# A change to a kernel

A Trainium2 kernel in raw Bass. Each change is traced through the code before it is run; then its result is given, and at the end why.

## The inputs

From the reference program:

~~~python
kernel_name = 'mk_decoder_postln_d1_seqx_r8_faa8b7'
~~~

The reference program's inputs, by name, type and shape:

~~~text
x: float32 [8, 256, 128]
ctx_1024: float32 [8, 256, 128]
L0_attn_ln_w: float32 [128]
L0_attn_ln_b: float32 [128]
L0_attn_W_in: float32 [128, 580]
L0_attn_dt_bias: float32 [4]
L0_attn_A_log: float32 [4]
L0_attn_D: float32 [4]
L0_attn_rms_w: float32 [256]
L0_attn_W_out: float32 [256, 128]
L0_xattn_Wq: float32 [128, 128]
L0_xattn_bq: float32 [128]
L0_xattn_Wk: float32 [128, 128]
L0_xattn_bk: float32 [128]
L0_xattn_Wv: float32 [128, 128]
L0_xattn_bv: float32 [128]
L0_xattn_Wo: float32 [128, 128]
L0_xattn_bo: float32 [128]
L0_ffn_gate_kernel: float32 [128, 8]
L0_ffn_w0: float32 [8, 128, 512]
L0_ffn_w1: float32 [8, 128, 512]
L0_ffn_wo: float32 [8, 512, 128]
~~~

## The kernel

This version passes the check below. Parts that the changes do not touch are left out, as marked.

~~~python
from contextlib import ExitStack
import itertools
import numpy as np
import concourse.bass as bass
from concourse import mybir
F32 = mybir.dt.float32
F32R = mybir.dt.float32r
I32 = mybir.dt.int32
U32 = mybir.dt.uint32
BF16 = mybir.dt.bfloat16
ACT = mybir.ActivationFunctionType
ALU = mybir.AluOpType
AX_X = mybir.AxisListType.X
P = 128
B = 8
S = 256
D = 128
NT = B * S // P
TPS = S // P
DI = 256
NS = 32
NH = 4
# ... lines 23 to 26 left out
AH = 16
# ... lines 28 to 32 left out
PAIRS_B = AH // 2
NPAIR = PAIRS_B * B
LEAD = 13
NE = 8
FF = 512
FC = FF // P
BANK = 512
TOPK = 2
T = B * S
# ... lines 42 to 50 stand in the diff
W_HEAD, W_REST, W_OUT, W_ALL = 0, 2 * FF, 4 * FF, 6 * FF
W_RING = NT * D // FF
PIECES = 3 * NE
XG, AHEAD = 8, 4
XT, TURNED_AHEAD, DOWN_LAG, HS = 3, 2, 3, 3
SCALE = 1.0 / float(np.sqrt(np.float32(HD)))
LEADS_IN = 33
# ... lines 58 to 63 left out
FIRST_STEP = -LEADS_IN - 10
SPLIT_LAG, ROWS_LAG = 0, 3
COLUMN_HALVES = (slice(0, P // 2), slice(P // 2, P))
def columns(*widths):
    ends = list(itertools.accumulate(widths))
    return [slice(e - w, e) for e, w in zip(ends, widths)], ends[-1]
# ... lines 70 to 77 stand in the diff
        self.engine, self.reached = engine, {}
    def wait_ge(self, sem, value):
        if self.reached.get(id(sem), 0) < value:
            self.engine.wait_ge(sem, value)
            self.reached[id(sem)] = value
class Own:
    def __init__(self, queue, sem):
        self.queue, self.sem, self.n = queue, sem, 0
    def step(self, instruction):
        instruction.then_inc(self.sem, 1)
        self.n += 1
    def settle(self):
        self.queue.wait_ge(self.sem, self.n)
class Bank:
    def __init__(self, queue):
        self.queue, self.sem, self.value = queue, None, 0
    def freed_at(self, sem, value):
        self.sem, self.value = sem, value
    def wait(self):
        if self.sem is not None:
            self.queue.wait_ge(self.sem, self.value)
def tile_step(t):
    return FIRST_PACE * min(t, FIRST_TILES) + PACE * max(t - FIRST_TILES, 0) - LEADS_IN
def mixer_step(n):
    for stage, lag in LAGS:
        for b in range(B):
            if n == tile_step(TPS * b + TPS - 1) + lag:
                yield stage, b
                if stage == "query":
                    yield "load_keys", b
    for stage, lag in TILE_LAGS:
        for t in range(NT):
            if n == tile_step(t) + lag:
                yield stage, t
# ... lines 112 to 125 stand in the diff
    (whole("out_project"), 6),
    (whole("turn_heads"), 5),
    (half("divide", 1), 3),
    (half("divide", 0), 2),
# ... lines 130 to 139 stand in the diff
    for i in range(NT + 1):
        if i < NT:
            yield "turn_normed", i
        if i >= 1:
            yield "project", i - 1
        if i % 2 == 1:
            yield "turn_context", i // 2
        elif i >= 2:
            yield "keys_values", i // 2 - 1
# ... lines 149 to 156 left out
def expert_halves():
    for i in range(SLOT_TILES + DOWN_LAG):
        first, second = [], []
        if i + AHEAD < SLOT_TILES:
            first.append(("load_tile", i + AHEAD))
        if i < SLOT_TILES:
            first.append(("up", i))
        if i >= DOWN_LAG:
            second.append(("down", i - DOWN_LAG))
        if i + TURNED_AHEAD < SLOT_TILES:
            second.append(("turn_x2", i + TURNED_AHEAD))
        if 1 <= i <= SLOT_TILES:
            second.append(("turn_hidden", i - 1))
# ... lines 170 to 193 stand in the diff
            yield "scores", exps, maxima
        if exps is not None:
            yield "exps", exps
        if maxima is not None:
            yield "maxima", maxima
        for stage, lag in (("split_maxima", SPLIT_LAG), ("maxima_out", ROWS_LAG)):
            b, late = divmod(n + LEAD + 1 - lag, PAIRS_B)
            if not late and 1 <= b <= B:
                yield stage, b - 1
        weighed = quad - 1
        if 0 <= weighed < NPAIR // 2:
            yield "weigh", weighed, odd
            if odd and weighed % GR == GR // 2 - 1:
                yield "evacuate", weighed // GR, 0
        yield from after_attention(n)
        yield from mixer_step(n)
        if n == LAST_MIXER + 4:
            for i in range(W_RING):
                yield "load_weights", i
        elif n >= LAST_MIXER + 6 and piece < PIECES:
            yield "split_weights", piece
            if W_RING <= piece + 2 < PIECES:
# ... lines 216 to 226 stand in the diff
USED, SELECTED, ADDRESSED = 6, 7, 8
RANKED, ADDRESSES = 5, 6
SIGNALS = (
    "consts_g steps_pe steps_v steps_a own_v "
    "var var_in rstd xn xn_t hT proj_mm proj dts rot ctx_t cT kv_mm split_hi split_lo valsb "
    "bc_t bcT score_mm score diff fall xdt skip xdec decay mat state_mm state off_mm "
    "y_mm y_sum y_gated sq yT_t yT rms_in rms out_mm r1 ln1_var ln1_in ln1 x1 x1_t x1T "
    "q_mm max_mm nmax nm_split nm_t nm_out exp_mm probs av_mm av_lo av_hi x1b heads_t o_norm o_t oT wo_mm "
    "r2 ln2_var ln2_in ln2 x2 x2_t x2T rows_x2 gate_mm logit ge topped chosen compared rank_mm counted w_hi w_lo "
# ... lines 236 to 243 left out
def build(nc, A, out):
    ctx = ExitStack()
    with ctx:
        def sb(name, shape, dt=F32):
            return ctx.enter_context(nc.sbuf_tensor(name, shape, dt))
        psum = ctx.enter_context(nc.psum_tensor("banks", [P, 8, BANK], F32))
        def bank(n, k=1):
            return psum[:, n, :] if k == 1 else psum[:, n:n + k, :].rearrange("p k n -> p (k n)")
        s = {name: ctx.enter_context(nc.semaphore(f"s_{name}")) for name in SIGNALS}
        a = {name: ctx.enter_context(nc.semaphore(f"a_{name}")) for name in ARRIVALS}
        TE, V, C, G = nc.tensor, nc.vector, nc.scalar, nc.gpsimd
        EXPS, MAXIMA, AV, MISC, Y_SUMS, MIX = bank(0, 2), bank(2, 2), bank(4), bank(5), bank(6), bank(7)
        first, kv, rest = sb("first", [P, N_FIRST]), sb("kv", [P, N_KV]), sb("rest", [P, N_REST])
        ident, w_in, dt_bias = first[:, IDENT], first[:, W_IN], first[:, DT_BIAS]
        wk, wv, bv = kv[:, W_K], kv[:, W_V], kv[:, B_V]
        causal, after, before = rest[:, CAUSAL], rest[:, BELOW], rest[:, ABOVE]
# ... lines 260 to 292 left out
        count = sb("count", [P, NE])
        picked = sb("picked", [P, TOPK, TPS, NE])
        rows = sb("rows", [P, 2, TOPK, TPS, ROW])
        zeros = sb("zeros", [P, ROW])
        base_e = sb("base_e", [P, TPS])
        gap = sb("gap", [P, TPS])
        gap_e = sb("gap_e", [P, TPS])
# ... lines 300 to 305 stand in the diff
        tile_at = sb("tile_at", [1, 2, SLOT_TILES], U32)
        clear_at = sb("clear_at", [P, NE], U32)
        scatter_u = sb("scatter_u", [P, SLOT_TILES], U32)
        mixer = ExitStack()
        def msb(name, shape, dt=F32):
# ... lines 311 to 365 left out
        x1b = cT[:, 0, :].rearrange("p (k d) -> p k d", k=TPS)
        w_raw = work.rearrange("p (r n) -> p r n", n=FF)
        y_slot, y_half = x1[:, 0:Y_RING, :], x1[:, Y_RING:Y_RING + 2, :]
        to_slots = x1[:, Y_RING + 2, 0:SLOT_TILES]
# ... lines 370 to 392 left out
        INIT = 16 * 3
        MAX_ROWS = 16
        def sums_turned(t):
            return (AV, MISC)[t]
        def second_slot(n):
            return n - LEAD > LAST_MIXER and (n - LEAD - LAST_MIXER) % 2 == 1
        def maxima_of(n):
            return bank(6, 2) if second_slot(n) else MAXIMA
# ... lines 401 to 416 stand in the diff
        def all_scattered(q):
            for r in range(Y_RING):
                q.wait_ge(a[f"y_out{r}"], 16 * len(range(r, SLOT_TILES, Y_RING)))
        def sync_program():
            q, SY = Queue(nc.sync), nc.sync
# ... lines 422 to 430 left out
            SY.dma_start(rest[:, :], A["rest"]).then_inc(a["w_rest"], 16)
            q.wait_ge(s["consts_g"], ZO_SET)
            for i, dram in enumerate((q_dram, k_dram)):
                SY.dma_start(dram.rearrange("b p c q -> p c b q")[:, 3],
                             zo[:, i, :].unsqueeze(1).to_broadcast([P, B, S])).then_inc(a["init_dram"], 16)
            q.wait_ge(s["consts_g"], ZEROS_SET)
            SY.dma_start(slots_dram[0:P, :], zeros[:, :]).then_inc(a["init_dram"], 16)
            def keys_values(b):
                slot = b % 2
                head, rest = (split_qk[:, slot, i, :].bitcast(F32) for i in range(2))
# ... lines 441 to 443 left out
                SY.dma_start(k_dram[b, :, 1, :], rest).then_inc(a[f"kw{slot}"], 16)
            def query(b):
                slot = b % 2
                head, rest = (split_qk[:, slot, i, :].bitcast(F32) for i in range(2))
                q.wait_ge(s["split_hi"], B + b + 1)
                q.wait_ge(s["split_lo"], B + b + 1)
                SY.dma_start(q_dram[b, :, 0:2, :], head.unsqueeze(1).to_broadcast([P, 2, S])).then_inc(a[f"qw{slot}"], 16)
                SY.dma_start(q_dram[b, :, 2, :], rest).then_inc(a[f"qw{slot}"], 16)
            def load_keys(b):
                r = b % RING
                q.wait_ge(a[f"kw{b % 2}"], 32 * (b // 2 + 1))
                q.wait_ge(a["init_dram"], INIT)
                q.wait_ge(s["exp_mm"], PAIRS_B * (b - RING + 1))
# ... lines 457 to 459 left out
            def load_queries(b):
                r = b % RING
                q.wait_ge(a[f"qw{b % 2}"], 32 * (b // 2 + 1))
                q.wait_ge(a["init_dram"], INIT)
                q.wait_ge(s["exp_mm"], PAIRS_B * (b - RING + 1))
# ... lines 465 to 467 left out
            def maxima_out(b):
                r = b % RING
                q.wait_ge(s["nm_out"], b + 1)
                q.wait_ge(s["nmax"], PAIRS_B * (b + 1))
                SY.dma_start(queries[3:P:16, r, :, :].bitcast(F32), nm_rows[:, :].bitcast(F32)).then_inc(a[f"mr{r}"], 16)
            def sums():
                q.wait_ge(s["steps_a"], CS_SET)
                SY.dma_start(cs_dram, cs_rows[:, :]).then_inc(a["cs_out"], 16)
            def load_sums(t):
                if t < TURNED_SUMS:
                    return
                q.wait_ge(a["cs_out"], 16)
                q.wait_ge(s["decay"], t - 3)
# ... lines 481 to 487 stand in the diff
                    at = SY.value_load(clear_at[0:1, e:e + 1], min_val=0, max_val=SLOT_ROWS - P)
                    SY.dma_start(slots_dram[bass.ds(at, P), :], zeros[:, :]).then_inc(a["init_dram"], 16)
# ... lines 490 to 499 stand in the diff
            def load_weights(n):
                e, i = divmod(n, 3)
                r = n % W_RING
                q.wait_ge(s["x1"], NT)
                q.wait_ge(s["q_mm"], B)
                q.wait_ge(a["qw0"], 32 * B // 2)
                q.wait_ge(a["qw1"], 32 * B // 2)
# ... lines 507 to 512 left out
            stages = dict(keys_values=keys_values, query=query, load_keys=load_keys, load_queries=load_queries,
                          maxima_out=maxima_out, load_weights=load_weights, sums=sums, load_sums=load_sums,
                          place_tiles=place_tiles, load_tile=load_tile)
# ... lines 516 to 528 left out
        def tensor_program():
            q = Queue(nc.tensor)
            misc, mix_bank = Bank(q), Bank(q)
            misc.freed_at(s["fall"], TURNED_SUMS)
            def turn_normed(t):
# ... lines 534 to 537 left out
                TE.transpose(bank(slot)[:, 0:P], xn[:, t, :], ident).then_inc(s["xn_t"], 1)
# ... lines 539 to 552 left out
            def keys_values(b):
# ... lines 554 to 557 left out
                TE.matmul(bank(7)[:, 0:S], wk[:, :], cT[:, slot, :], start=True, stop=True).then_inc(s["kv_mm"], 1)
# ... lines 559 to 570 left out
            def sums():
                q.wait_ge(s["steps_v"], A_READY)
                q.wait_ge(s["valsb"], NT)
                q.wait_ge(s["split_lo"], B)
                a_flat = a_raw[:, :, :].rearrange("p t h -> p (t h)")
                TE.matmul(bank(6)[0:NT * NH, 0:P], a_flat, causal, start=True, stop=True)
                TE.matmul(bank(7)[:, 0:NT * NH], after, a_flat, start=True, stop=True).then_inc(s["steps_pe"], 1)
                q.wait_ge(s["steps_a"], CS_SET)
                TE.transpose(bank(6)[:, P:P + NT * NH], cs_rows[:, :], ident[0:NT * NH, 0:NT * NH]).then_inc(s["steps_pe"], 1)
# ... lines 580 to 665 left out
            def scores(n, later):
                if later is not None:
# ... lines 668 to 672 left out
                    if second_slot(later):
                        q.wait_ge(s["y_sum"], NT)
                        mix_bank.wait()
# ... lines 676 to 680 left out
                for k in range(TPS):
                    for i in range(2):
                        last = k == TPS - 1 and i == 1
                        if n is not None:
                            m = exponent(n, k, i)
                            if last:
                                m.then_inc(s["exp_mm"], 1)
# ... lines 688 to 691 left out
            def maxima_out(b):
                q.wait_ge(s["nm_split"], 2 * (b + 1))
                misc.wait()
# ... lines 695 to 699 left out
            def weigh(quad, k):
                b, r = divmod(quad, GR)
                if k == 0:
                    q.wait_ge(s["probs"], 2 * quad + 2)
                    q.wait_ge(s["steps_v"], AV_ZERO)
# ... lines 705 to 712 left out
            def divide(b, half):
                q.wait_ge(s["av_lo"], b + 1)
                q.wait_ge(s["av_hi"], b + 1)
                misc.wait()
# ... lines 717 to 720 left out
            def turn_heads(b):
                q.wait_ge(s["o_norm"], TPS * b + 2)
                misc.wait()
# ... lines 724 to 727 left out
            def out_project(b):
                misc.wait()
# ... lines 730 to 734 left out
            def split_x2(b):
                q.wait_ge(s["x2"], TPS * b + 2)
                misc.wait()
# ... lines 738 to 741 left out
            def gate_top(b):
                misc.wait()
# ... lines 744 to 750 left out
            def rank_chosen(b):
                q.wait_ge(s["chosen"], b + 1)
                q.wait_ge(s["consts_g"], ROUTE_CONSTS)
                misc.wait()
# ... lines 755 to 758 left out
                for t in range(TPS):
                    m = TE.matmul(MISC[:, TPS * NE:(TPS + 1) * NE], ones_b[:, :], chosen[:, t, :],
                                  start=t == 0, stop=t == TPS - 1)
                m.then_inc(s["rank_mm"], 1)
                misc.freed_at(s["counted"], b + 1)
            def rank_tiles(part):
                q.wait_ge(s["steps_v"], 3 * part + USED)
                q.wait_ge(s["consts_g"], ROUTE_CONSTS)
                if part == 0:
                    q.wait_ge(s["nmax"], NPAIR)
# ... lines 769 to 777 stand in the diff
                q.wait_ge(a[f"g{i % XG}"], 16 * (i // XG + 1))
                q.wait_ge(s["nmax"], NPAIR)
                q.wait_ge(s["xT_lo"], i - 1)
                q.wait_ge(s["y_add"], i - 2 * TURNED_AHEAD - 1)
                TE.transpose(shared(i)[1], xg[:, i % XG, 0:D], ident).then_inc(s["xg_t"], 1)
            expert_at = {}
            def expert_of(i):
                q.wait_ge(s["steps_v"], tile_ready(i))
                expert_at[i] = TE.value_load(tile_at[0:1, 0, i:i + 1], min_val=0, max_val=(NE - 1) * W_ALL)
            def up(i):
# ... lines 788 to 791 left out
                if i == 1:
                    q.wait_ge(s["probs"], NPAIR)
                for n, (xh, c) in enumerate(((0, W_HEAD), (0, W_REST), (1, W_HEAD))):
# ... lines 795 to 797 left out
                    if n == 1 and i + 1 < SLOT_TILES:
                        expert_of(i + 1)
                m.then_inc(s["up_mm"], 1)
            def turn_hidden(i):
                slot = i % 2
# ... lines 803 to 809 stand in the diff
            def down(i):
                slot = i % HS
                yb, _ = shared(i)
                q.wait_ge(s["hsT_hi"], i + 1)
                q.wait_ge(s["hsT_lo"], i + 1)
                q.wait_ge(s["xT_lo"], min(i + 2 * TURNED_AHEAD + 1, SLOT_TILES))
# ... lines 816 to 828 left out
            middle = dict(mix_matrix=mix_matrix, mix=mix, turn_mixed=turn_mixed, mix_project=mix_project,
                          turn_x1=turn_x1, query=query, scores=scores, maxima_out=maxima_out, weigh=weigh,
                          divide=divide, turn_heads=turn_heads, out_project=out_project, split_x2=split_x2,
                          gate_top=gate_top, rank_chosen=rank_chosen, rank_tiles=rank_tiles, place_tiles=place_tiles,
# ... lines 833 to 836 left out
        def vector_program():
            q = Queue(nc.vector)
            own = Own(q, s["own_v"])
            def norm_inputs(g):
# ... lines 841 to 850 left out
                for t in tt:
                    V.tensor_scalar(xn[:, t, :], x_in[:, t, :], mv[:, t, 0:1], rstd[:, t:t + 1],
                                    ALU.subtract, ALU.mult).then_inc(s["xn"], 1)
            def project(t):
# ... lines 855 to 857 left out
                V.tensor_tensor(dts[:, t, :], pb[:, DZ:DIN], dt_bias[:, :], ALU.add).then_inc(s["dts"], 1)
            def keys_values(b):
                slot = b % 2
                q.wait_ge(s["split_hi"], b + 1)
                V.scalar_tensor_tensor(split_qk[:, slot, 1, :], bank(7)[:, 0:S], kv[:, B_K],
                                       split_qk[:, slot, 0, :].bitcast(F32), ALU.add, ALU.subtract).then_inc(s["split_lo"], 1)
                q.wait_ge(s["kv_mm"], 2 * b + 2)
                q.wait_ge(s["consts_g"], VALS_ONES)
                for k in range(TPS):
                    V.tensor_tensor(
                        vals[:, TPS * b + k, :, 0:HD], bank(6)[:, S + k * P:S + (k + 1) * P].rearrange("p (h d) -> p h d", d=HD),
                        bv[:, :].rearrange("p (h d) -> p h d", d=HD), ALU.add).then_inc(s["valsb"], 1)
            def rotate(b):
# ... lines 871 to 880 left out
                V.tensor_tensor(rot[:, :, tt, 0:ROPE], rot[:, :, tt, 0:ROPE], rsc[:, :, :, :], ALU.add).then_inc(s["rot"], 1)
            def softplus():
                q.wait_ge(s["dts"], NT)
                V.scalar_tensor_tensor(sp_d[:, :], dts_flat, -1.0, dts_flat, ALU.mult, ALU.min).then_inc(s["steps_v"], 1)
# ... lines 885 to 899 left out
                V.scalar_tensor_tensor(dts_flat, dts_flat, 0.0, sp_l[:, :], ALU.max, ALU.add).then_inc(s["steps_v"], 1)
                q.wait_ge(s["steps_a"], NEG_A_EXP)
                q.wait_ge(s["steps_v"], DT_READY)
                V.scalar_tensor_tensor(a_raw[:, :, :], dts[:, :, :], -1.0, neg_a[:, :].unsqueeze(1).to_broadcast([P, NT, NH]),
                                       ALU.mult, ALU.mult).then_inc(s["steps_v"], 1)
# ... lines 905 to 917 left out
            def mix(t):
                b, k = divmod(t, TPS)
                bb, ring = b % 2, t % 4
                add = skip[:, ring].rearrange("p h c -> p (h c)")
                q.wait_ge(s["y_mm"], t + 1)
                if k == 1:
# ... lines 924 to 932 left out
                    add = yoff[:, :]
# ... lines 934 to 970 left out
            def split_maxima(b):
                raw = nm[:, b % 2].rearrange("p k (j r) -> p k j r", r=GR)
                q.wait_ge(s["nmax"], PAIRS_B * (b + 1))
# ... lines 974 to 976 left out
                V.tensor_tensor(nm_parts[:, :, :, 1, :], raw, nm_parts[:, :, :, 0, :].bitcast(F32), ALU.subtract).then_inc(s["nm_split"], 1)
            def evacuate(b, half):
                if half:
                    q.wait_ge(s["av_mm"], GR * (b + 1))
                    q.wait_ge(s["heads_t"], TPS * b)
                    q.wait_ge(a["init_dram"], INIT)
                    V.tensor_copy(avT[:, BANK:], AV).then_inc(s["av_hi"], 1)
            def divide(b, half):
# ... lines 985 to 993 left out
            def out_project(b):
                q.wait_ge(s["wo_mm"], b + 1)
                q.wait_ge(s["x1b"], b + 1)
                q.wait_ge(s["x2"], TPS * b)
                V.tensor_tensor(r2.rearrange("p k d -> p (k d)"), MISC[:, 0:S], x1b.rearrange("p k d -> p (k d)"),
                                ALU.add).then_inc(s["r2"], 1)
# ... lines 1000 to 1005 left out
            def x2_norm(b):
                q.wait_ge(s["ln2"], b + 1)
                q.wait_ge(s["r1"], TPS * (b + 1))
                for k in range(TPS):
                    V.tensor_scalar(x2[:, TPS * b + k, :], r2[:, k, :], mv2[:, k, 0:1], rs2[:, k:k + 1],
                                    ALU.subtract, ALU.mult).then_inc(s["x2"], 1)
            def gate_top(b):
                q.wait_ge(s["gate_mm"], b + 1)
                V.tensor_copy(logit[:, :, :].rearrange("p t e -> p (t e)"), MISC[:, 0:TPS * NE]).then_inc(s["logit"], 1)
# ... lines 1015 to 1021 left out
            def choose(b):
# ... lines 1023 to 1030 left out
                V.tensor_tensor(chosen[:, :, :], choice[:, 0], choice[:, 1], ALU.add).then_inc(s["chosen"], 1)
            def rank_chosen(b):
# ... lines 1033 to 1039 left out
                q.wait_ge(s["consts_g"], ROUTE_CONSTS)
                q.wait_ge(s["counted"], b)
# ... lines 1042 to 1051 left out
                q.wait_ge(a[f"slots{b % 2}"], 16 * TOPK * TPS * (b // 2))
                own.step(V.tensor_reduce(places, picked[:, :, :, :].rearrange("p k t e -> p (k t) e"), AX_X, ALU.add))
                own.step(V.tensor_copy(row[:, 0, :, ROW_WEIGHT], share))
                own.step(V.tensor_tensor(row[:, 1, :, ROW_WEIGHT], gap_e[:, :], share, ALU.mult))
                own.step(V.scalar_tensor_tensor(row[:, :, :, ROW_CODE].rearrange("p k t -> p (k t)"), placed[:, 0:TOPK * TPS], 0.0,
                                                codes[:, b], ALU.mult, ALU.add))
                own.settle()
                own.step(V.tensor_copy(place_u[:, b % 2], places))
# ... lines 1060 to 1081 stand in the diff
                ranks, tiles_of = tile_sums(part)[0], TILE_GROUPS[part]
                n = tiles_of.stop - tiles_of.start
# ... lines 1084 to 1095 stand in the diff
            def up(i):
                slot = i % 2
                q.wait_ge(s["sil"], i + 1)
                q.wait_ge(s["turn_mm"], i - 1)
                V.tensor_tensor(hid[:, slot, :], sil[:, slot, :], up_bank(i, 1), ALU.mult).then_inc(s["hid"], 1)
            def turn_hidden(i):
# ... lines 1102 to 1104 left out
                V.tensor_tensor(hsT[:, i % HS, 1, :], hidden_bank(i), hsT[:, i % HS, 0, :].bitcast(F32),
                                ALU.subtract).then_inc(s["hsT_lo"], 1)
            def turn_x2(i):
                q.wait_ge(s["xT_hi"], i + 1)
                q.wait_ge(s["up_mm"], i - XT + 1)
                V.tensor_tensor(xT[:, i % XT, 1, :], shared(i)[1],
                                xT[:, i % XT, 0, :].bitcast(F32), ALU.subtract).then_inc(s["xT_lo"], 1)
# ... lines 1112 to 1114 left out
            def down(i):
                q.wait_ge(s["y_half"], i + 1)
                q.wait_ge(a[f"y_out{i % Y_RING}"], 16 * (i // Y_RING))
                V.scalar_tensor_tensor(y_slot[:, i % Y_RING, :], shared(i)[0][:, 0:D], xg[:, i % XG, ROW_WEIGHT:ROW], y_half[:, i % 2, :],
                                       ALU.mult, ALU.add).then_inc(s["y_add"], 1)
            V.memset(one[:, :], 1.0).then_inc(s["steps_v"], 1)
# ... lines 1121 to 1125 left out
            middle = dict(mix_matrix=mix_matrix, mix=mix, mix_residual=mix_residual, mix_norm=mix_norm,
                          query=query, maxima=maxima, split_maxima=split_maxima, evacuate=evacuate,
                          divide=divide, out_project=out_project, x2_norm=x2_norm, gate_top=gate_top, choose=choose,
                          rank_chosen=rank_chosen, count_tiles=count_tiles,
                          rank_tiles=rank_tiles, place_tiles=place_tiles,
# ... lines 1131 to 1146 left out
            for t in range(END_TILES[3], END_TILES[4]):
                V.tensor_scalar(x2[:, t, :], x2[:, t, :], mv[:, t, 0:1], rstd[:, t:t + 1],
                                ALU.subtract, ALU.mult).then_inc(s["out_dve"], 1)
        def scalar_program():
# ... lines 1151 to 1161 left out
            def project(t):
                q.wait_ge(s["proj_mm"], t + 1)
                C.activation(proj[:, t, :], bank(2 + 2 * (t % 2), 2)[:, 0:DZ], ACT.Silu).then_inc(s["proj"], 1)
            def turn_context(b):
                q.wait_ge(s["ctx_t"], b + 1)
                q.wait_ge(s["kv_mm"], 2 * (b - 1))
                C.activation(cT[:, b % 2, :], bank(6)[:, 0:S], ACT.Identity).then_inc(s["cT"], 1)
            def keys_values(b):
# ... lines 1170 to 1173 left out
                C.activation(split_qk[:, slot, 0, :], bank(7)[:, 0:S], ACT.Identity, bias=kv[:, B_K]).then_inc(s["split_hi"], 1)
            def softplus():
                C.preload_act_table_set("natural_log_exp_and_others")
                q.wait_ge(s["steps_v"], SP_IN)
                q.wait_ge(s["steps_v"], ONE_SET)
# ... lines 1179 to 1183 left out
            def turn_bc(g):
                q.wait_ge(s["bc_t"], g + 1)
                C.activation(bcT[:, g].rearrange("p i l -> p (i l)"), bank(g)[:, 0:2 * P], ACT.Identity).then_inc(s["bcT"], 1)
            def sums():
                q.wait_ge(s["steps_pe"], SUMS_MM)
                C.activation(cs_rows[:, :], bank(6)[0:NT * NH, 0:P], ACT.Identity).then_inc(s["steps_a"], 1)
                C.activation(dec[:, :, :].rearrange("p t h -> p (t h)"), bank(7)[:, 0:NT * NH], ACT.Exp).then_inc(s["steps_a"], 1)
# ... lines 1191 to 1247 left out
            def evacuate(b, half):
# ... lines 1249 to 1253 left out
            def turn_heads(b):
# ... lines 1255 to 1257 left out
            def split_x2(b):
# ... lines 1259 to 1275 left out
            def silu_table():
# ... lines 1277 to 1301 left out
            middle = dict(mix_exps=mix_exps, mix_matrix=mix_matrix, mix_square=mix_square, turn_mixed=turn_mixed, turn_x1=turn_x1, query=query, maxima_out=maxima_out, exps=exps, evacuate=evacuate,
                          turn_heads=turn_heads, split_x2=split_x2, split_weights=split_weights, silu_table=silu_table,
# ... lines 1304 to 1317 left out
        def pool_program():
# ... lines 1319 to 1332 left out
            def mask_decays(t):
# ... lines 1334 to 1338 left out
                G.tensor_tensor(wide, wide, cs[:, t, :].unsqueeze(2).to_broadcast([P, NH, P]), ALU.subtract).then_inc(s["diff"], 1)
            def scale_inputs(t):
# ... lines 1341 to 1343 left out
                q.wait_ge(s["steps_v"], DT_READY)
                q.wait_ge(s["y_mm"], t - 3)
                q.wait_ge(s["xdec"], (t - 4) // TPS + 1)
                G.tensor_tensor(xdt[:, r], xs, dts[:, t, :].unsqueeze(2).to_broadcast([P, NH, HP]), ALU.mult).then_inc(s["xdt"], 1)
                q.wait_ge(s["y_sum"], t - 3)
                G.tensor_tensor(skip[:, r], xs, d_skip[:, :].unsqueeze(2).to_broadcast([P, NH, HP]), ALU.mult).then_inc(s["skip"], 1)
# ... lines 1350 to 1355 left out
            def mix(t):
                b, k = divmod(t, TPS)
                q.wait_ge(s["y_sum"], t + 1)
                G.tensor_tensor(y[:, b % 2, k, :], y[:, b % 2, k, :], proj[:, t, 0:DI], ALU.mult).then_inc(s["y_gated"], 1)
            def turn_mixed(b):
                bb = b % 2
                q.wait_ge(s["sq"], TPS * (b + 1))
                G.tensor_scalar(ss[:, bb, :], ss[:, bb, :], 1.0, DI * 1e-6, ALU.mult, ALU.add).then_inc(s["rms_in"], 1)
                q.wait_ge(s["rms_in"], b + 1)
                q.wait_ge(s["r1"], TPS * (b - 1))
                G.tensor_tensor(rms[:, bb, :], ss[:, bb, :], minus_half[:, 0:TPS], ALU.pow).then_inc(s["rms"], 1)
            def mix_residual(b):
                bb = b % 2
                q.wait_ge(s["ln1_var"], TPS * (b + 1))
                G.tensor_scalar(mv1[:, bb, :, 1], mv1[:, bb, :, 1], 1.0, 0.25 * 1e-5, ALU.mult, ALU.add).then_inc(s["ln1_in"], 1)
                q.wait_ge(s["ln1_in"], b + 1)
                q.wait_ge(s["x1"], TPS * (b - 1))
                G.tensor_tensor(rs1[:, bb, :], mv1[:, bb, :, 1], minus_half[:, 0:TPS], ALU.pow).then_inc(s["ln1"], 1)
            def out_project(b):
                q.wait_ge(s["ln2_var"], TPS * (b + 1))
                G.tensor_scalar(mv2[:, :, 1], mv2[:, :, 1], 1.0, 1e-5, ALU.mult, ALU.add).then_inc(s["ln2_in"], 1)
                q.wait_ge(s["ln2_in"], b + 1)
                q.wait_ge(s["x2"], TPS * b)
                G.tensor_tensor(rs2[:, :], mv2[:, :, 1], minus_half[:, 0:TPS], ALU.pow).then_inc(s["ln2"], 1)
            def evacuate(b, half):
# ... lines 1381 to 1384 left out
                G.tensor_tensor(x1b, x1[:, TPS * b:TPS * b + TPS, :],
                                bo[:, :].unsqueeze(1).to_broadcast([P, TPS, D]), ALU.add).then_inc(s["x1b"], 1)
            def choose(b):
                q.wait_ge(s["topped"], TPS * (b + 1))
                q.wait_ge(s["counted"], b)
                q.wait_ge(s["consts_g"], E_SET)
                G.tensor_tensor(gap[:, :], top[:, :, 1], top[:, :, 0], ALU.subtract).then_inc(s["ge"], 1)
                q.wait_ge(s["ge"], 2 * b + 1)
                G.tensor_tensor(gap_e[:, :], base_e[:, :], gap[:, :], ALU.pow).then_inc(s["ge"], 1)
# ... lines 1394 to 1396 left out
                for i in range(TOPK * TPS):
                    k, t = divmod(i, TPS)
                    G.tensor_scalar(choice[:, k, t], iota[:, 0:NE], topi[:, t, k:k + 1], None, ALU.is_equal).then_inc(s["compared"], 1)
                q.wait_ge(s["compared"], TOPK * TPS * (b + 1))
                G.tensor_tensor(chosen[:, :, :], choice[:, 0], choice[:, 1], ALU.add).then_inc(s["chosen"], 1)
            def place_chosen(b):
                q.wait_ge(s["counted"], b + 1)
# ... lines 1404 to 1407 left out
            def split_weights(n):
                e, i = divmod(n, 3)
                raw = w_raw[:, n % W_RING, :]
                if i < 2:
                    head, rest = (w_split[:, e, c + i * FF:c + (i + 1) * FF] for c in (W_HEAD, W_REST))
                else:
                    raw = raw.rearrange("p (c d) -> p c d", c=FC)
                    head, rest = (w_split[:, e, W_OUT:].rearrange("p (c h d) -> p c h d", c=FC, h=2)[:, :, h, :] for h in range(2))
                q.wait_ge(s["w_hi"], n + 1)
                G.tensor_tensor(rest, raw, head.bitcast(F32), ALU.subtract).then_inc(s["w_lo"], 1)
# ... lines 1418 to 1422 left out
            G.memset(minus_half[:, :], -0.5).then_inc(s["consts_g"], 1)
            G.memset(zo[:, 0, :], 0.0).then_inc(s["consts_g"], 1)
            G.memset(zo[:, 1, :], 1.0).then_inc(s["consts_g"], 1)
            G.memset(base_e[:, :], float(np.exp(1.0))).then_inc(s["consts_g"], 1)
            G.memset(zeros[:, :], 0.0).then_inc(s["consts_g"], 1)
            G.memset(vals[:, :, :, HD:HD + 1], 1.0).then_inc(s["consts_g"], 1)
            for stage, *at in front_order():
                if stage == "norm_inputs":
                    norm_inputs(*at)
# ... lines 1432 to 1437 stand in the diff
            middle = dict(mask_decays=mask_decays, scale_inputs=scale_inputs, mix=mix, turn_mixed=turn_mixed,
                          mix_residual=mix_residual, evacuate=evacuate, out_project=out_project, choose=choose, place_chosen=place_chosen,
                          split_weights=split_weights, down=down)
            for stage, *at in middle_order():
                if stage in middle:
                    middle[stage](*at)
            for g, tt in end_groups():
                q.wait_ge(s["end_var"], tt.stop)
                G.tensor_scalar(rs_u[:, tt], mv[:, tt, 1], 1.0, 1e-5, ALU.mult, ALU.add).then_inc(s["end_in"], 1)
# ... lines 1447 to 1453 left out
                G.tensor_tensor(rs_u[:, tt], mv[:, tt, 0], rstd[:, tt], ALU.mult).then_inc(s["end_scaled"], 1)
                q.wait_ge(s["end_scaled"], g + 1)
                G.tensor_scalar(rs_u[:, tt], rs_u[:, tt], -1.0, None, ALU.mult).then_inc(s["end_ln"], 1)
# ... lines 1457 to 1461 left out
def shape_constants():
    i = np.arange(P)[:, None]
    j = np.arange(P)[None, :]
    n = np.arange(TOPK * TPS)
    row_of = T * (n // TPS) + TPS * np.arange(B)[:, None] + n % TPS
# ... lines 1467 to 1472 stand in the diff
    ang = np.arange(S, dtype=np.float32)[:, None] * inv[None, :]
    cos, sin = np.cos(ang).astype(np.float32), np.sin(ang).astype(np.float32)
    cos = np.repeat(cos, 2, 1)
    sin = np.stack([-sin, sin], -1).reshape(S, ROPE)
    rope = [np.repeat(t.reshape(TPS, P, 1, ROPE), 2, 2).transpose(1, 0, 2, 3).reshape(P, -1) for t in (cos, sin)]
# ... lines 1478 to 1508 left out
~~~

## The check

Each version is built for the chip and then run in the instruction-level simulator with its race detector on. The run must end, and the outputs must be finite and agree with the reference within bounds. A version can fail by a data race, a semaphore race, a deadlock, NaN or inf, wrong values, a read of memory that it has not written, or a refusal by the build. The simulator fills memory that was never written with NaN and refuses most reads of bytes that still belong to an earlier tile. The race detector takes semaphore waits and drains, with what follows from them, as order. Queue order serves between TensorE's matmuls and transposes, except in the row-tile case below; on another engine it does not order a compute instruction's write after an earlier compute instruction's read, whatever the distance. It also counts as data races, when nothing orders them, two engines on one PSUM bank and 32-partition quadrant, reads included; two matmuls from different row tiles of one tiling mode into one bank and quadrant; and two Pool instructions in which different Q7 cores both read or both write the same 16 partitions, the cores being counted from each operand's start partition. A wait on an engine's compute instruction covers its earlier compute instructions. Most reads of SBUF or PSUM bytes last written under another tensor's name are refused, padding included.

## Change 1, to the kernel above

~~~diff
--- before.py
+++ after.py
@@ -42,9 +42,11 @@
 SLOT_TILES = TOPK * T // P + NE - 1
 LT = T // P
 PAIRS = T * TOPK
-FULL_BATCHES = 5
-FULL_TILES = -(-(FULL_BATCHES * S * TOPK - NE * (P - 1)) // P)
-TILE_GROUPS = (slice(0, FULL_TILES), slice(FULL_TILES, SLOT_TILES))
+FULL_BATCHES = (5, 7)
+FULL_TILES = [-(-(b * S * TOPK - NE * (P - 1)) // P) for b in FULL_BATCHES]
+LAST_PART = len(FULL_BATCHES)
+PART_BATCHES = (*FULL_BATCHES, B)
+TILE_GROUPS = [slice(t, u) for t, u in zip([0, *FULL_TILES], [*FULL_TILES, SLOT_TILES])]
 ROW, ROW_CODE, ROW_WEIGHT = D + 2, D, D + 1
 EXPERT_ROWS = T + P
 SLOT_ROWS = P + NE * EXPERT_ROWS
@@ -70,8 +72,8 @@
 (IDENT, W_IN, LN_W, LN_B, DT_BIAS), N_FIRST = columns(P, DIN, 1, 1, NH)
 (W_K, W_V, B_Q, B_K, B_V), N_KV = columns(D, D, 1, 1, D)
 (ROPE_CS, W_O_MIX, A_LOG), N_MIX = columns(2 * TPS * 2 * ROPE, 2 * D, NH)
-(CAUSAL, BELOW, ABOVE, EXPERT_OFFSET, W_Q, W_O, B_O, D_SKIP, RMS_W, GATE, MASK, CODES, SPARE, IOTA, ROW_BASE), N_REST = columns(
-    P, P, P, 1, D, D, D, NH, 2, NE, NE, B * TOPK * TPS, SLOT_TILES, SLOT_TILES, 1)
+(CAUSAL, BELOW, ABOVE, EXPERT_OFFSET, W_Q, W_O, B_O, D_SKIP, RMS_W, GATE, MASK, CODES, SPARE, IOTA, ROW_BASE, FULL_BASE), N_REST = columns(
+    P, P, P, 1, D, D, D, NH, 2, NE, NE, B * TOPK * TPS, SLOT_TILES, SLOT_TILES, 1, 1)
 Y_RING = 6
 class Queue:
     def __init__(self, engine):
@@ -112,14 +114,14 @@
 def after_attention(n):
     for (stage, lag), sooner in zip(AFTER, SOONER):
         for b in range(B):
-            if n == PAIRS_B * (b + 1) + 1 + (sooner if b >= CHOSEN_BY_POOL else lag):
+            if n == PAIRS_B * (b + 1) + 1 + (sooner if b >= SOON_FROM else lag):
                 yield from stage(b)
 def whole(name):
     return lambda b: ((name, b),)
 def half(name, part):
     return lambda b: ((name, b, part),)
 AFTER = (
-    (lambda b: (("rank_chosen", b), ("place_chosen", b)), 15),
+    (lambda b: (("rank_chosen", b), ("place_chosen", b)), 13),
     (lambda b: (("gate_top", b), ("choose", b)), 9),
     (whole("split_x2"), 8),
     (whole("x2_norm"), 7),
@@ -130,10 +132,29 @@
     (half("evacuate", 1), 0),
 )
 SOONER = (10, 9, 7, 6, 5, 4, 3, 2, 0)
-CHOSEN_BY_POOL = B - 2
-LAST_AFTER = 16
-COUNTED = (PAIRS_B * FULL_BATCHES + 1 + 15, PAIRS_B * B + 1 + 10)
-EXPERTS_FROM = NPAIR
+SOON_FROM = B - 2
+CHOSEN_BY_POOL = B - 1
+COUNTED = PAIRS_B * FULL_BATCHES[0] + 1 + 13
+END_HALVES = {
+    0: (("silu_table",), ("weigh", NPAIR // 2 - 1, 0), ("split_x2", B - 2)),
+    1: (("weigh", NPAIR // 2 - 1, 1), ("evacuate", B - 1, 0), ("evacuate", B - 1, 1)),
+    2: (("gate_top", B - 2), ("choose", B - 2)),
+    4: (("divide", B - 1, 0),),
+    5: (("rank_chosen", B - 2), ("place_chosen", B - 2)),
+    6: (("divide", B - 1, 1),),
+    7: (("count_tiles", 1),),
+    8: (("turn_heads", B - 1),),
+    9: (("rank_tiles", 1),),
+    10: (("out_project", B - 1),),
+    11: (("place_tiles", 1),),
+    12: (("x2_norm", B - 1),),
+    14: (("split_x2", B - 1),),
+    16: (("gate_top", B - 1), ("choose", B - 1)),
+    18: (("rank_chosen", B - 1), ("place_chosen", B - 1)),
+    20: (("count_tiles", 2),),
+    21: (("rank_tiles", 2),),
+    22: (("place_tiles", 2),),
+}
 LAST_MIXER = tile_step(NT - 1) + LAGS[0][1]
 def front_order():
     yield "norm_inputs", 0
@@ -170,24 +191,20 @@
         yield first
         yield second
 def tiles_step(n):
-    for part, counted in enumerate(COUNTED):
-        for stage, lag in (("count_tiles", 1), ("rank_tiles", 2), ("place_tiles", 3)):
-            if n == counted + lag:
-                yield stage, part
-    if n == EXPERTS_FROM - 4:
+    for stage, lag in (("count_tiles", 1), ("rank_tiles", 2), ("place_tiles", 3)):
+        if n == COUNTED + lag:
+            yield stage, 0
+    if n == NPAIR - 4:
         for i in range(AHEAD):
             yield "load_tile", i
-    if n == EXPERTS_FROM - 2:
+    if n == NPAIR - 2:
         for i in range(TURNED_AHEAD):
             yield "turn_x2", i
         yield "expert_of", 0
 def middle_order():
-    halves = expert_halves()
     piece = 0
-    for n in range(FIRST_STEP, NPAIR + 1 + LAST_AFTER):
+    for n in range(FIRST_STEP, NPAIR):
         quad, odd = divmod(n, 2)
-        if n == EXPERTS_FROM:
-            yield "silu_table",
         exps = n if 0 <= n < NPAIR else None
         maxima = n + LEAD if 0 <= n + LEAD < NPAIR else None
         if exps is not None or maxima is not None:
@@ -216,11 +233,10 @@
                 yield "load_weights", piece + 2
             piece += 1
         yield from tiles_step(n)
-        if n >= EXPERTS_FROM:
-            yield from next(halves)
-    for rest in halves:
-        yield from rest
-HALF_SET, ZO_SET, E_SET, ZEROS_SET, VALS_ONES, ROUTE_CONSTS, W_OUT_SET = 1, 3, 4, 5, 6, 9, 11
+    for h, half_tile in enumerate(expert_halves()):
+        yield from END_HALVES.get(h, ())
+        yield from half_tile
+HALF_SET, ZO_SET, E_SET, ZEROS_SET, VALS_ONES, ROUTE_CONSTS, W_OUT_SET = 1, 3, 4, 5, 6, 10, 12
 ONE_SET, SP_IN, DT_READY, A_READY, AV_ZERO = 1, 2, 3, 4, 5
 SP_EXP, SP_LN, NEG_A_EXP, CS_SET, DEC_SET = 1, 2, 3, 4, 7
 SUMS_MM, CS_T = 1, 2
@@ -300,6 +316,7 @@
         place_u = sb("place_u", [P, 2, TOPK * TPS], U32)
         of_row = sb("of_row", [P, NE])
         rows_of = sb("rows_of", [P, 1])
+        used_s = sb("used_s", [P, 1])
         used_b = sb("used_b", [P, 1], BF16)
         in_full = sb("in_full", [P, 1])
         slot_tile = sb("slot_tile", [P, 1])
@@ -401,16 +418,17 @@
         def up_bank(i, j):
             return bank(2 * ((i + 1) % 2) + j)
         def hidden_bank(i):
-            return bank(4) if i < FULL_TILES else bank(4 + i % 2)
+            return bank(4) if i < FULL_TILES[-1] else bank(4 + i % 2)
         def tile_sums(part):
             sums = bank(2) if part == 0 else MISC
             at = sums[0:1, P:P + 2 * P].rearrange("p (i c) -> p i c", i=2)[:, :, 0:len(range(SLOT_TILES)[TILE_GROUPS[part]])]
             return sums[:, 0:1], at
         def tile_counts(part):
-            sums = bank(2) if part == 0 else MISC
-            return sums[:, 2 * NE:3 * NE], sums[:, NE:NE + 1]
+            if part:
+                return count[:, :], used_s[:, :]
+            return bank(2)[:, 2 * NE:3 * NE], bank(2)[:, NE:NE + 1]
         def tile_ready(i):
-            return 3 * (i >= FULL_TILES) + ADDRESSED
+            return 3 * sum(i >= n for n in FULL_TILES) + ADDRESSED
         def shared(i):
             y, turned = bank(6 + i % 2)[:, 0:2 * D], bank(6 + i % 2)[:, 2 * D:3 * D]
             return y, turned
@@ -481,7 +499,7 @@
                 src = cs_dram[NH * t:NH * (t + 1)].rearrange("(o h) l -> o (h l)", o=1).to_broadcast([P, NH * P])
                 SY.dma_start(cs_wide[:, t % 4].rearrange("p h l -> p (h l)"), src).then_inc(a[f"cs{t % 4}"], 16)
             def place_tiles(part):
-                if part == 0:
+                if part < LAST_PART:
                     return
                 q.wait_ge(s["steps_v"], 3 * part + USED)
                 for e in range(NE):
@@ -490,10 +508,10 @@
             def load_tile(i):
                 q.wait_ge(s["steps_v"], tile_ready(i))
                 for r in range(2):
-                    batches = range(r, FULL_BATCHES if i < FULL_TILES else B, 2)
+                    batches = range(r, PART_BATCHES[sum(i >= n for n in FULL_TILES)], 2)
                     q.wait_ge(a[f"slots{r}"], 16 * len(batches) * TOPK * TPS)
-                q.wait_ge(a["init_dram"], INIT + 16 * NE * (i >= FULL_TILES))
-                q.wait_ge(s["exp_mm"], PAIRS_B * (FULL_BATCHES + 1))
+                q.wait_ge(a["init_dram"], INIT + 16 * NE * (i >= FULL_TILES[-1]))
+                q.wait_ge(s["exp_mm"], PAIRS_B * (FULL_BATCHES[0] + 1))
                 q.wait_ge(s["y_add"], i - XG + 1)
                 at = SY.value_load(tile_at[0:1, 1, i:i + 1], min_val=0, max_val=SLOT_ROWS - P)
                 SY.dma_start(xg[:, i % XG, :], slots_dram[bass.ds(at, P), :]).then_inc(a[f"g{i % XG}"], 16)
@@ -769,9 +787,14 @@
                 else:
                     misc.wait()
                 TE.matmul(tile_sums(part)[0], before_b[:, :], used_b[:, :], start=True, stop=True).then_inc(s["steps_pe"], 1)
+                if part:
+                    misc.freed_at(s["steps_v"], 3 * part + SELECTED)
             def place_tiles(part):
                 at, tiles_of = tile_sums(part)[1], TILE_GROUPS[part]
                 q.wait_ge(s["steps_v"], 3 * part + SELECTED)
+                if part:
+                    misc.wait()
+                    misc.freed_at(s["steps_v"], 3 * part + ADDRESSED)
                 TE.matmul(at[:, 0, :], rest[:, EXPERT_OFFSET], to_slots[:, tiles_of], start=True, stop=True)
                 TE.matmul(at[:, 1, :], rest[:, ROW_BASE], to_slots[:, tiles_of], start=True, stop=True).then_inc(s["steps_pe"], 1)
             def turn_x2(i):
@@ -803,7 +826,7 @@
                 q.wait_ge(s["hid"], i + 1)
                 q.wait_ge(s["av_lo"], B)
                 q.wait_ge(s["av_hi"], B)
-                q.wait_ge(s["hsT_lo"], i if i < FULL_TILES else i - 1)
+                q.wait_ge(s["hsT_lo"], i if i < FULL_TILES[-1] else i - 1)
                 for c in range(FC):
                     m = TE.transpose(hidden_bank(i)[:, c * P:(c + 1) * P], hid[:, slot, c * P:(c + 1) * P], ident)
                 m.then_inc(s["turn_mm"], 1)
@@ -1060,22 +1083,19 @@
                 own.settle()
                 V.tensor_tensor(count[:, :], count[:, :], total, ALU.add).then_inc(s["counted"], 1)
             def count_tiles(part):
-                if part == 0:
-                    q.wait_ge(s["counted"], FULL_BATCHES)
-                else:
-                    q.wait_ge(s["counted"], B)
+                q.wait_ge(s["counted"], PART_BATCHES[part])
+                if part == LAST_PART:
                     own.step(V.tensor_copy(clear_at[:, :], count[:, :]))
                 counts, used = tile_counts(part)
-                own.step(V.tensor_copy(counts, count[:, :]))
+                if part == 0:
+                    own.step(V.tensor_copy(counts, count[:, :]))
                 own.settle()
                 own.step(V.tensor_tensor(of_row[:, :], of_expert, counts, ALU.mult))
                 own.settle()
                 own.step(V.tensor_reduce(rows_of[:, :], of_row[:, :], AX_X, ALU.add))
                 own.settle()
-                if part == 0:
-                    own.step(V.tensor_scalar(used, rows_of[:, :], 1.0 - P, rest[:, ROW_BASE], ALU.add, ALU.is_gt))
-                else:
-                    own.step(V.tensor_scalar(used, rows_of[:, :], rest[:, ROW_BASE], in_full[:, :], ALU.is_gt, ALU.subtract))
+                first_row = rest[:, ROW_BASE if part == LAST_PART else FULL_BASE]
+                own.step(V.tensor_scalar(used, rows_of[:, :], first_row, in_full[:, :], ALU.is_gt, ALU.subtract))
                 own.settle()
                 V.tensor_copy(used_b[:, :], used).then_inc(s["steps_v"], 1)
             def rank_tiles(part):
@@ -1084,12 +1104,12 @@
                 q.wait_ge(s["steps_pe"], 2 * part + RANKED)
                 own.step(V.tensor_copy(slot_tile[:, :], ranks))
                 own.settle()
-                q.wait_ge(s["x1b"], FULL_BATCHES)
+                q.wait_ge(s["x1b"], FULL_BATCHES[0])
                 V.scalar_tensor_tensor(to_slots[:, tiles_of], iota[:, 0:n], slot_tile[:, :],
                                        tile_counts(part)[1].to_broadcast([P, n]), ALU.is_equal, ALU.mult).then_inc(s["steps_v"], 1)
-                if part == 0:
-                    q.wait_ge(s["steps_v"], SELECTED)
-                    own.step(V.tensor_reduce(in_full[:, :], to_slots[:, tiles_of], AX_X, ALU.add))
+                if part < LAST_PART:
+                    q.wait_ge(s["steps_v"], 3 * part + SELECTED)
+                    own.step(V.tensor_reduce(in_full[:, :], to_slots[:, 0:tiles_of.stop], AX_X, ALU.add))
             def place_tiles(part):
                 q.wait_ge(s["steps_pe"], 2 * part + ADDRESSES)
                 V.tensor_copy(tile_at[:, :, TILE_GROUPS[part]], tile_sums(part)[1]).then_inc(s["steps_v"], 1)
@@ -1432,6 +1452,7 @@
             q.wait_ge(a["w_rest"], W_REST_N)
             G.tensor_copy(before_b[:, :], before).then_inc(s["consts_g"], 1)
             G.memset(ones_b[:, :], 1.0).then_inc(s["consts_g"], 1)
+            G.memset(in_full[:, :], 0.0).then_inc(s["consts_g"], 1)
             G.tensor_scalar(count[:, :], iota[:, 0:NE], float(EXPERT_ROWS), float(P), ALU.mult, ALU.add).then_inc(s["consts_g"], 1)
             for c in range(2):
                 G.tensor_scalar(w_out[:, c, :], w_out[:, c, :], rms_w[:, c:c + 1], 0.5 * float(np.sqrt(DI)), ALU.mult, ALU.mult).then_inc(s["consts_g"], 1)
@@ -1467,6 +1488,7 @@
     slot = np.arange(SLOT_TILES)[None, :]
     same = np.ones((P, 1))
     tables = [(CAUSAL, i <= j), (BELOW, i > j), (ABOVE, i < j), (EXPERT_OFFSET, i // LT * W_ALL), (ROW_BASE, P + i // LT * EXPERT_ROWS + P * (i % LT)),
+              (FULL_BASE, 2 * P - 1 + i // LT * EXPERT_ROWS + P * (i % LT)),
               (MASK, i // LT == np.arange(NE)[None, :]),
               (CODES, Y_RING * P + NT * i + row_of.reshape(1, -1)), (SPARE, i + P * (slot % Y_RING)), (IOTA, same * slot)]
     inv = (1.0 / np.float32(10000.0) ** (np.arange(0, ROPE, 2, dtype=np.float32) / np.float32(ROPE))).astype(np.float32)
~~~

### Trace

1. Hunks in order.
- Constants: `FULL_BATCHES = (5, 7)`. 5\*512−1016=1544 gives 13 tiles and 3584−1016=2568 gives 21. Groups are 0:13, 13:21 and 21:39; LAST_PART=2.
- `rest` gains a one-column FULL_BASE.
- `after_attention`: threshold SOON_FROM=6; rank lag 15 becomes 13.
- CHOSEN_BY_POOL becomes 7, COUNTED becomes 54, and END_HALVES is new.
- `tiles_step` keeps only part 0. `middle_order` stops at n=63, then runs expert halves with END_HALVES in front. ROUTE_CONSTS=10, W_OUT_SET=12.
- `used_s` [P,1] F32 is new.
- `hidden_bank`, `tile_counts`, `tile_ready`, SP `place_tiles` and `load_tile` take three parts.
- TensorE rank and place get `misc` waits and frees (bank 5).
- `turn_hidden` threshold is 21.
- Vector `count_tiles` and `rank_tiles` are generalised.
- Pool memsets `in_full`.
- The host table gains FULL_BASE.

2. Does the shortened loop lose a stage of batches 5 to 7? Batch 5's rank falls at 48+1+13=62. Batch 6: evacuate 57, divides 59 and 60, heads 61, out_project 62, x2_norm 63. Its split_x2 would be 64, gate 66, rank 67. END_HALVES carries these at h0, h2, h5. Batch 7: evacuates h1, divides h4/h6, heads h8, out h10, norm h12, split h14, gate and choose h16, rank and place h18. `weigh` of quad 31 was n=64 and 65, now h0 and h1. The last scores and exps are n=63; the last maxima is n=50. `split_maxima` of batch 7 is n=50 and `maxima_out` n=53. Nothing of attention is dropped.

3. Are all 24 `split_weights` pieces still yielded? They start at LAST_MIXER+6, one per step, and must finish by 63, so LAST_MIXER must be at most 34. FIRST_PACE, PACE, FIRST_TILES and LAGS are left out, so this cannot be computed. Experts started at n=64 before too, which favours pieces finishing earlier without proving it. It stays a residual risk, not a finding.

4. Part 0 timing. rank_chosen(4) is at n=54; count, rank and place are at 55, 56, 57. Bank 2 belongs to MAXIMA, whose last use is n=50, and Vector itself issues those reads and waits for the last of them (`nmax` ≥ 64) in `split_maxima` of batch 7 at n=50. TensorE waits `nmax` NPAIR. load_tile at 60 and expert_of at 62 follow place_tiles(0). up(0) uses banks 2 and 3 after `expert_of` waited for ADDRESSED=8, which follows Vector's reads of bank 2.

5. Constant counts. Pool order: minus_half 1, zo 2 and 3, base_e 4, zeros 5, vals 6, before_b 7, ones_b 8, in_full 9, count 10, w_out 11 and 12. ROUTE_CONSTS=10 covers `in_full` and `count`. Vector's `rank_chosen` waits for it before the first `count_tiles`, so `in_full` is written and ordered before its first read.

6. Full test, part 0. The old test was rows_of−127 > ROW_BASE. FULL_BASE is 2P−1+… = ROW_BASE+127, so rows_of > FULL_BASE is the same, minus `in_full`=0. Both pointer scalars are fp32. Part 1 has at least 21 full tiles, 13 already selected, so at least 8 remain for 8 slots. `in_full` sums only selected slots 0:21. Part 2 has at most 39−21=18 left for 18 slots. Values agree, including when more than 13 tiles are full after five batches: the unselected ones keep in_full=0 and compete again.

7. Vector buffers across parts. `used_s` is written by an own step and settled before `used_b` copies it. The STT in rank_tiles(1) reads it and raises steps_v to 10; `if part < LAST_PART` waits for 10, so count_tiles(2) may overwrite it and rank_tiles(2) may overwrite `slot_tile`. `used_b`: Vector waited steps_pe 2\*part+5 (5, then 7), meaning TensorE finished the earlier matmul. `of_row` and `rows_of` are settled. `in_full`'s reduce is an own step, and the next count_tiles settles before reading; its write follows the settled read. `count` is now read directly: `counted` ≥ 7 covers its writer, and `own.settle()` covers the read before rank_chosen(7) at h18 rewrites it. For part 2, clear_at's copy is settled also. These close.

8. Semaphore values. steps_v: 6,7,8 / 9,10,11 / 12,13,14. tile_ready(12)=8, tile_ready(13)=11, tile_ready(21)=14. steps_pe for ranks and addresses: 5,6 / 7,8 / 9,10. SP clears wait 12, which `3*part+USED` gives for part 2. All match.

9. MISC order on TensorE: split_x2(6), gate(6), divide(7,0), rank(6), divide(7,1), heads(7), rank_tiles(1), out_project(7), place_tiles(1), split_x2(7), gate, rank, rank_tiles(2), place_tiles(2). Can out_project overwrite the ranks early? `misc.freed_at(..., 3 * part + SELECTED)` makes it wait for 10, and Vector copied and settled the ranks before issuing that STT. place_tiles(1) waits for out_project's own release, and split_x2(7) waits for 11, the address copy. The address matmuls have K=128, one output partition and n=8, at columns 128 and 256 of bank 5. Vector's counts left PSUM for parts 1 and 2, so no new Vector write meets that bank. Some frees inside the attention stages are left out; their printed `misc.wait()` calls remain.

10. Does bank 5 meet hidden tiles? For i<21 hidden_bank is bank 4. First odd tile 21 is turned at h45, after expert_of(21) waited for 14. Tile 22 on bank 4 waits hsT_lo ≥ 21, covering tile 20; tile 23 waits 22, covering tile 21. turn_hidden(0) at h3 waits for av_lo and av_hi = B, produced from h1. Closed.

11. Slot data. load_tile(13) is at h18. It waits slots0 ≥ 16\*4\*4=256 and slots1 ≥ 192 (batches 1,3,5). Could batch 7's increments fill the 192? rank_chosen(7) waits 16\*4\*3=192 on slots1 before forming the new addresses, so no. The same argument covers slots0 at 192 for part 0. A full tile lies wholly below its expert's count, so neither batch 7's scatter nor the zero clears (rows from the final count up, within T+P) touch it. Tiles from 21 wait for INIT+128.

12. Cycles? V count_tiles(1) at h7 needs rank(6) at h5. TensorE h8 needs V's divide at h6. TensorE h9 needs V h7 and Scalar's heads at h8. V h9 needs TensorE h9. SP's clears at h22 need V h20; load_tile(21) comes at h34. place_chosen(7) on Pool is at h18, before any load that needs it. y_add needed by load_tile(14) at h20 is 7, from down(6) at h19. Every wait points backwards in the shared order.

13. Aliases: `to_slots` is x1 tile 8, batch 4; the wait for x1b ≥ 5 covers its reader. y_slot and y_half are x1 tiles 0 to 7, batches 0 to 3, away from batch 7's tiles 14 and 15. Batch 7's tail now runs later beside the experts, down(0) being h7 as before; remaining aliases are in omitted lines. CHOSEN_BY_POOL=7 moves batch 6's comparison to Pool; `compared` still reaches 4(b+1) there.

14. Weighing. No printed line fails. The riskiest new access is bank 5 shared by rank_tiles(1) and out_project(7), closed by `misc.freed_at(s["steps_v"], 3 * part + SELECTED)`. What remains open is the number of weight pieces before n=64 (a deadlock if short) and unseen aliases. The forecast is a pass.

Verdict before the run: it passes the check (chance of passing: 77 in 100).

### Result

The version failed with a data race.

~~~text
PsumBankConflict: PSUM bank conflict (core 0): Activation READ(banks) and the earlier PE WRITE(banks) both use PSUM bank 4, partitions 0-31, and nothing orders them: the earlier instruction is PE instruction #1299 and engine Activation is only synchronized with PE instructions through #1298.
Prior Instruction I-2831 :  PE Matmult out=[dt.float32@banks_set+2304:[[4096, 9], [1, 256]]] in=[dt.float32@probs_all_set+2304:[[4096, 128], [1, 256]], dt.float32@vals_set+2187:[[2304, 128], [1, 9]]] start_tensor_calc=False stop_tensor_calc=True tile_size=(128, 32) tile_position=(0, 0) 
Current Instruction I-8346 : ACT Activation out=[dt.float32@avT_set:[[1024, 128], [1, 512]]] in=[dt.float32@banks_set+2048:[[4096, 128], [1, 512]], 0, 1, 0] func=ActivationFunctionType.Identity  update:S[s_av_lo]++1
~~~

## Trying a fix

Activation's read fills `avT` columns 0 to 511 from all of bank 4 and raises `s_av_lo`, so it is `evacuate` of half 0. The PE write, #1299, is at 2304, column 256 of bank 4. Its `vals` offset 2187 is 15*144+27: tile 15, head 3, likely in quad 31. Activation is ordered only through #1298. `middle_order` already yields `evacuate` 7, 0 after quad 29, at n=61 (61//2-1=29, and 29%4=1 with `GR` likely 4), inside the loop that ends at 63. The new `END_HALVES` entry 1 yields it again after `weigh` of quad 31, by when the bank holds the second half; its wait likely counts only quad 29. The repair must evacuate each half once. Another wait would only copy wrong data over half 0. No other `END_HALVES` stage repeats one from the loop.

~~~diff
--- before.py
+++ after.py
@@ -138,5 +138,5 @@
 END_HALVES = {
     0: (("silu_table",), ("weigh", NPAIR // 2 - 1, 0), ("split_x2", B - 2)),
-    1: (("weigh", NPAIR // 2 - 1, 1), ("evacuate", B - 1, 0), ("evacuate", B - 1, 1)),
+    1: (("weigh", NPAIR // 2 - 1, 1), ("evacuate", B - 1, 1)),
     2: (("gate_top", B - 2), ("choose", B - 2)),
     4: (("divide", B - 1, 0),),
~~~

With the duplicate gone, half 0 of batch 7 is copied only at n=61, after quad 29 and before quad 30 reuses bank 4, and `av_lo` ends at 8, the count that `divide` and `turn_hidden` wait for. Half 1 keeps its place and its `av_mm` wait of `GR * (b + 1)`. No count of another stage changes. The remaining risk is a fault later in the run: left-out aliases, the new bank 5 sharing, or weight pieces unfinished at n=63. Chance of passing: 83 in 100.

The patched version passed the check.

The pass bears out that the extra stage was the fault, and that batch 7's remaining low-half copy is ordered as the detector asks; the patched version was not run on a chip. The patch cures the fault, adds no wait and gives up no part of the change. The tries guessed at left-out lines for the repeated stage's wait and for `GR`, though printed lines bear out 4: `GR * (b + 1)` counts `av_mm` over 32 quads in 8 batches.

## Why change 1 failed

The rule is that two engines on one PSUM bank and quadrant must be ordered; the check states it, and so does the Trainium skill's page on PSUM. Before the change one generator yielded each stage: `middle_order` gave the low half once per batch, and `AFTER` gave only `half("evacuate", 1)`.

A chip would be harmed. The skill says that such an overlap raises `PSUM_COLLISION` and mostly gives the reader wrong data. Even a clean second read would put later quads in the low half of `avT`, and `divide` at h4, whose wait for `av_lo` ≥ 8 the first evacuation already meets, could read them (not run).

The trace in hindsight. Step 2 went wrong. It listed "Batch 7: evacuates h1" and asked only whether a stage was lost, closing with "Nothing of attention is dropped". It never asked whether a stage now appears twice.

The moved tail owed only half 1. Vector's `V.tensor_copy(avT[:, BANK:], AV)` shows that bank 4 by then carries the other half.

Step 10 repeats the error: "av_lo and av_hi = B, produced from h1". `av_lo` reaches 8 from the n=61 evacuation, and the h1 copy would raise it to 9. Step 14 then named the new `misc` handover on bank 5 as the riskiest access, while the extra reader of bank 4 went unexamined. That handover passed the check in the patched version.

To carry over. When a generated schedule is cut short and its tail is written out by hand, count each stage and argument over both parts: each must occur as often as its work calls for, which here is once. A repeated PSUM evacuation can read a bank that later matmuls have already reused.
